# Decoder layer: selective scan, masked cross-attention and ternary quantized feed-forward

A Trainium2 kernel in Tile, and a series of changes to it. Each change is traced through the code, then its result is given.

The kernel runs one decoder layer per batch b. The steps are input projection and convolution (`prep`), a selective scan on VectorE (`scan`), gating, output projection and two-pass masked cross-attention (`attn`), and a quantized feed-forward block (`ffn`). All steps are events on one heap keyed by a trace clock. Batch b is offset by `T = b * NSL`, which is 32 per batch, so neighbouring batches interleave. `chain` serialises the PSUM tags `lg`, `mm` and `sc` (1, 1 and 3 banks): it books `free[tag]` for `dur` and requeues a taker that comes too early. Dependencies and slot releases follow the order in which events are traced, and `tc.manual_schedule` keeps SP and Pool in that order.

## The inputs

The reference program's inputs, by name, type and shape:

~~~text
x: float32 [16, 256, 512]
ctx_2048: float32 [16, 256, 512]
mask_Bx1x2048_fk1: float32 [16, 1, 512]
L0_attn_W_in_states: float32 [1024, 512]
L0_attn_W_in_gates: float32 [1024, 512]
L0_attn_conv_w: float32 [1024, 4]
L0_attn_conv_b: float32 [1024]
L0_attn_W_dt: float32 [128, 1024]
L0_attn_W_b: float32 [16, 1024]
L0_attn_W_c: float32 [16, 1024]
L0_attn_W_dtproj: float32 [1024, 128]
L0_attn_b_dtproj: float32 [1024]
L0_attn_A_log: float32 [1024, 16]
L0_attn_D: float32 [1024]
L0_attn_W_out: float32 [512, 1024]
L0_xattn_Wq: float32 [256, 256]
L0_xattn_bq: float32 [256]
L0_xattn_Wk: float32 [256, 256]
L0_xattn_bk: float32 [256]
L0_xattn_Wv: float32 [256, 256]
L0_xattn_bv: float32 [256]
L0_ffn_w_gate_up: float32 [4096, 512]
L0_ffn_w_down: float32 [512, 2048]
~~~

## The kernel

This version passes the check below.

~~~python
import heapq
from contextlib import ExitStack
import concourse.bass as bass
import concourse.tile as tile
from concourse import mybir
from concourse.masks import make_identity
from concourse._compat import with_exitstack
F32 = mybir.dt.float32
F32R = mybir.dt.float32r
BF16 = mybir.dt.bfloat16
FP8 = mybir.dt.float8e4
AF = mybir.ActivationFunctionType
ALU = mybir.AluOpType
AX = mybir.AxisListType
PSUM = bass.MemoryType.PSUM
DRAM = bass.MemoryType.DRAM
P = 128
L = 256
H = 512
DI = 1024
NS = 16
NDT = DI // P
NH = 16
HD = 16
F = 2048
G = 2
NEG = 1000000.0
DSC = 0.25
MAGIC = 12582912.0
LN_EPS = 1e-5
Q_EPS = 1e-5
RM = 6 * HD
RX = RM + 9
KR = RX + 3
UB = 4
BANKS = {"lg": 1, "mm": 1, "sc": 3}
VW = HD + 1
NB4 = 4
DB = P // NB4
HB = 6
PTB = 2
QKB = 4
WB = 2
DRB = 4
NSL = 32
PREP = -23.0
WSTAT, WQ0, WQ1 = -21.0, 2.0, 2.0
SOFT = -9.3
GATE = (21.4, 23.2, 27.6, 31.4)
OUTP = (25.2, 34.2)
ATT = 40.4
GLEAD = 4.0
WLEAD = (15.0, 7.0)
SLAG = 8
NORM = 82.5
FFN = 91.0
@with_exitstack
def decoder_kernel(ctx, tc, x, xT, ctx_in, mask, winT, wdtT, wbcT, wdpT, woutT, dvec, wqkvT, bqk, bv, wguT, wdnT, out):
    nc = tc.nc
    NB = x.shape[0]
    cp = ctx.enter_context(tc.tile_pool(name="const", bufs=1))
    mp = ctx.enter_context(tc.tile_pool(name="mamba", bufs=1))
    ap_ = ctx.enter_context(tc.tile_pool(name="attn", bufs=1))
    ps = ctx.enter_context(tc.tile_pool(name="ps", bufs=1, space=PSUM))
    dr = ctx.enter_context(tc.tile_pool(name="dram", bufs=1, space=DRAM))
    uid = [0]
    def nm(s):
        uid[0] += 1
        return f"{s}_{uid[0]}"
    def after(later, earlier, sync=False):
        k = mybir.DependencyClass.Sync if sync else mybir.DependencyClass.NoSync
        tc.add_manual_dep(later.ins, earlier.ins.name, mybir.DependencyInfo(k, mybir.DependencyReason.DATA), reason="order")
    def const(shape, dt, s):
        return cp.tile(shape, dt, tag=s, name=s)
    def mt(tag, shape, bufs, dt=F32):
        return mp.tile(shape, dt, tag=tag, name=nm(tag), bufs=bufs)
    def at(tag, shape, bufs, dt=F32):
        return ap_.tile(shape, dt, tag=tag, name=nm(tag), bufs=bufs)
    def qf(shape, dt=F32):
        return ap_.tile(shape, dt, tag="qf", name=nm("qf"), bufs=2)
    heap = []
    now = [0.0]
    def at_time(t, f):
        uid[0] += 1
        heapq.heappush(heap, (t, uid[0], f))
    def defer(dt, f):
        at_time(now[0] + dt, f)
    def wload(src, tag="wr", bufs=3, dt=F32):
        w = mp.tile(list(src.shape), dt, tag=tag, name=nm(tag), bufs=bufs)
        nc.sync.dma_start(out=w, in_=src)
        return w
    def mm_ps(shape, t):
        return ps.tile(shape, F32, tag=t, name=nm(t), bufs=BANKS[t])
    free = {t: [-1e9] * n for t, n in BANKS.items()}
    def chain(t, stages, tag=None, dur=0.0, n=1):
        def go():
            if tag:
                f = free[tag]
                wait = max(f[:n])
                if wait > now[0] + 1e-6:
                    at_time(wait, go)
                    return
                free[tag] = f[n:] + [now[0] + dur] * n
            for dt, fn in stages:
                if dt:
                    defer(dt, fn)
                else:
                    fn()
        at_time(t, go)
    ident = const([P, P], F32, "ident")
    make_identity(nc, ident)
    dv = const([P, NDT, 23], F32, "dv")
    nc.sync.dma_start(out=dv, in_=dvec)
    cw = const([P, NDT, 5], F32, "cw")
    nc.vector.tensor_scalar(cw, dv[:, :, 0:5], 0.5, None, ALU.mult)
    mhalf = const([P, 2], F32, "mhalf")
    nc.vector.memset(mhalf, -0.5)
    nmag = const([P, 1], F32, "nmag")
    nc.vector.memset(nmag, -MAGIC)
    pmag = const([P, 1], F32, "pmag")
    nc.vector.memset(pmag, MAGIC)
    sel = const([P, DB], F32, "sel")
    nc.vector.tensor_reduce(sel, ident.rearrange("p (d n) -> p d n", n=NB4), AX.X, ALU.add)
    place = const([P, NB4], F32, "place")
    nc.vector.tensor_reduce(place, ident.rearrange("p (d n) -> p n d", n=NB4), AX.X, ALU.add)
    al = mt("ts", [P, NDT, NS], 1)
    nc.scalar.activation(al, dv[:, :, 7:23], AF.Exp)
    A = const([P, NDT, NB4, NS // NB4], F32, "A")
    for g in range(NB4):
        rep = mt("s", [P, DB, NB4], 3)
        nc.vector.tensor_copy(rep, ident[:, DB * g : DB * g + DB].unsqueeze(2).broadcast_to([P, DB, NB4]))
        p = mm_ps([P, NDT, NB4, NS // NB4], "lg")
        nc.tensor.matmul(
            p.rearrange("p t n j -> p (t n j)"), rep.rearrange("p d n -> p (d n)"), al.rearrange("p t s -> p (t s)"), start=True, stop=True
        )
        nc.vector.tensor_scalar(A[:, :, g, :], p[:, :, 0, :], place[:, 0:1], -1.0, ALU.mult, ALU.mult)
        for n in range(1, NB4):
            t = mt("tmp", [P, NDT, NS // NB4], 2)
            nc.vector.tensor_scalar(t, p[:, :, n, :], place[:, n : n + 1], -1.0, ALU.mult, ALU.mult)
            nc.vector.tensor_tensor(A[:, :, g, :], A[:, :, g, :], t, ALU.add)
    dA_t = []
    for i in range(2):
        t = ps.tile([P, 2, L], F32, tag=f"dA{i}", name=f"dA{i}", bufs=1)
        nc.vector.memset(t[:, :, 0:1], 0.0)
        dA_t.append(t)
    dA_i = [0]
    av_t = ps.tile([P, 2, L], F32, tag="av", name="av", bufs=1)
    avl = [None]
    vaug_f = const([P, 4, NH * VW + 16], F32, "vaug")
    nc.gpsimd.memset(vaug_f, 1.0)
    vaug = vaug_f[:, :, : NH * VW].rearrange("p s (h v) -> p s h v", v=VW)
    sqk_t = [dr.tile([NH, RM, 2, H], BF16, tag=f"sqk{i}", name=f"sqk{i}") for i in range(2)]
    mrow = dr.tile([NB, KR - RM, 2, H], BF16, tag="mrow", name="mrow")
    ident_b = const([P, P], BF16, "ident_b")
    nc.vector.tensor_copy(ident_b, ident)
    wdt_t = const([P, NDT, P], F32, "wdt")
    wbc_t = const([P, NDT, 2 * NS], F32, "wbc")
    wqkv_t = const([P, 2, 768], F32, "wqkv")
    def setup_weights():
        nc.sync.dma_start(out=wdt_t, in_=wdtT)
        nc.sync.dma_start(out=wbc_t, in_=wbcT)
    bqk_t = const([P, 2, 2], F32, "bqk")
    bv_t = const([P, 256], F32, "bvt")
    def setup_mask():
        nc.sync.dma_start(out=wqkv_t, in_=wqkvT)
        nc.sync.dma_start(out=bqk_t, in_=bqk)
        nc.sync.dma_start(out=bv_t, in_=bv.broadcast_to([P, 256]))
        msk = qf([NB, 2, H])[:, 0, :]
        nc.sync.dma_start(out=msk, in_=mask.rearrange("b o t -> (b o) t"))
        g = qf([NB, 2, H])[:, 0, :]
        nc.vector.tensor_scalar(g, msk, -1.0, NEG / DSC, ALU.add, ALU.mult)
        for src, rq, rk in ((msk, ((0, 3, 5), (1, 4), (2,)), None), (g, ((6,), (7,), (8,)), ((0, 1, 2), (3, 4), (5,)))):
            r = src
            for k in range(3):
                part = mt("tmp", [NB, 2, H], 2, BF16)[:, 0, :]
                nc.scalar.copy(part, r)
                for row in rq[k]:
                    nc.sync.dma_start(out=mrow[:, row, 0, :], in_=part)
                if rk is not None:
                    for row in rk[k]:
                        nc.sync.dma_start(out=mrow[:, row, 1, :], in_=part)
                if k < 2:
                    d = at("pT", [NB, G, H], PTB)[:, 0, :]
                    nc.vector.tensor_tensor(d, r, part, ALU.subtract)
                    r = d
        for k, v in ((0, 0.0), (1, 1.0)):
            c = mt("tmp", [NB, 2, H], 2, BF16)[:, 0, :]
            nc.vector.memset(c, v)
            for row in range(6 if k else 9, 12):
                nc.sync.dma_start(out=mrow[:, row, k, :], in_=c)
    gu_q = dr.tile([4, P, 2, 4 * 512], FP8, tag="gu_q", name="gu_q")
    dn_q = dr.tile([2, P, 2, 4 * 512], FP8, tag="dn_q", name="dn_q")
    wsc = const([P, 2], F32, "wsc")
    wiv = const([P, 2], F32, "wiv")
    wst = const([P, 24], F32, "wst")
    def w_load(j):
        c, r = divmod(j, 2)
        src = wguT[:, 2 * r : 2 * r + 2, c * 512 : (c + 1) * 512] if c < 8 else wdnT[:, (c - 8) * 4 + 2 * r : (c - 8) * 4 + 2 * r + 2, :]
        w = at("hq", [P, 2, 512], 4)
        nc.sync.dma_start(out=w, in_=src)
        return w
    def setup_w():
        W = {}
        def load(j):
            W[j] = w_load(j)
        def stat(j):
            nc.vector.tensor_reduce(wst[:, j : j + 1], W.pop(j), AX.XY, ALU.add, apply_absolute_value=True)
        def total():
            s2 = at("ws2", [P, 2], 1)
            nc.vector.tensor_reduce(s2[:, 0:1], wst[:, 0:16], AX.X, ALU.add)
            nc.vector.tensor_reduce(s2[:, 1:2], wst[:, 16:24], AX.X, ALU.add)
            pt = mm_ps([P, 512], "mm")
            ones = at("hq", [P, P], 4)
            nc.vector.memset(ones, 1.0)
            nc.tensor.matmul(pt[:, 0:2], ones, s2, start=True, stop=True)
            nc.vector.tensor_scalar(wsc[:, 0:1], pt[:, 0:1], 1.0 / (2 * F * H), Q_EPS, ALU.mult, ALU.max)
            nc.vector.tensor_scalar(wsc[:, 1:2], pt[:, 1:2], 1.0 / (F * H), Q_EPS, ALU.mult, ALU.max)
            nc.vector.reciprocal(wiv, wsc)
        def clip(j):
            w = W[j]
            k = 0 if j < 16 else 1
            nc.vector.tensor_scalar(w, w, wiv[:, k : k + 1], 1.0, ALU.mult, ALU.min)
            nc.vector.tensor_scalar(w, w, -1.0, MAGIC, ALU.max, ALU.add)
        def quant(j):
            c, r = divmod(j, 2)
            q = mt("fw", [P, 2, 512], 2, FP8)
            nc.scalar.activation(q, W.pop(j), AF.Identity, bias=nmag, saturate=False)
            dst = gu_q[c % 4][:, c // 4] if c < 8 else dn_q[(c - 8) // 2][:, c % 2]
            nc.sync.dma_start(out=dst[:, r * 1024 : (r + 1) * 1024], in_=q.rearrange("p a b -> p (a b)"))
        for j in range(24):
            t = WSTAT + 0.7 * j
            at_time(t - 1.3, lambda j=j: load(j))
            at_time(t, lambda j=j: stat(j))
            t = WQ0 + WQ1 * j
            at_time(t - 1.2, lambda j=j: load(j))
            at_time(t, lambda j=j: clip(j))
            at_time(t + 0.35, lambda j=j: quant(j))
        chain(WSTAT + 0.7 * 24 + 0.2, [(0, total)], "mm", 0.3)
    def layernorm(r, o, t):
        st = at("lst", [P, 2, 6], 2)
        mv = at("lmv", [P, 2, 2], 2)
        rs = at("lrs", [P, 2], 2)
        nb = at("lnb", [P, 2], 2)
        def stats(i):
            nc.vector.bn_stats(st[:, i, :], r[:, i, :])
            nc.vector.bn_aggr(mv[:, i, :], st[:, i, :])
        def small():
            nc.gpsimd.tensor_scalar(rs, mv[:, :, 1], LN_EPS, None, ALU.add)
            nc.gpsimd.tensor_tensor(rs, rs, mhalf, ALU.pow)
            nc.gpsimd.tensor_tensor(nb, mv[:, :, 0], rs, ALU.mult)
            nc.gpsimd.tensor_scalar(nb, nb, -1.0, None, ALU.mult)
        def scale(i):
            nc.scalar.activation(o[:, i, :], r[:, i, :], AF.Identity, bias=nb[:, i : i + 1], scale=rs[:, i : i + 1])
        for i in range(2):
            at_time(t + 0.2 * i, lambda i=i: stats(i))
            at_time(t + 1.0 + 0.2 * i, lambda i=i: scale(i))
        at_time(t + 0.5, small)
    S = [{} for _ in range(NB)]
    def xload(b):
        t = mt("xT", [P, 4, L], 2)
        nc.sync.dma_start(out=t, in_=xT[b].rearrange("(k p) l -> p k l", p=P))
        return t
    win_q, win_t, win_i = [], {}, [0]
    def win_next():
        if win_i[0] < len(win_q):
            _, c0, key = win_q[win_i[0]]
            win_t[key] = wload(winT[:, :, c0 : c0 + 2 * P], "win", WB)
            win_i[0] += 1
    def win_use(ps_t, xt, key):
        project(ps_t, xt, win_t.pop(key))
        defer(0.1, win_next)
    def project(ps_t, xt, ws):
        for i in range(2):
            for k in range(4):
                nc.tensor.matmul(ps_t[:, i, :], ws[:, k, i * P : (i + 1) * P], xt[:, k, :], start=k == 0, stop=k == 3)
    def prep(b):
        st = S[b]
        st["u"] = [None, None]
        T = b * NSL
        def load():
            st["xT"] = xload(b)
        def inproj(d0, t):
            V = {}
            win_q.append((t, d0 * P, (b, d0)))
            def mult():
                V["hs"] = mm_ps([P, 2, L], "lg")
                win_use(V["hs"], st["xT"], (b, d0))
            def first(i):
                if i == 0:
                    V["z"] = mt("tmp", [P, 2, L], 2)
                d = d0 + i
                nc.scalar.activation(V["z"][:, i, :], V["hs"][:, i, :], AF.Identity, bias=cw[:, d, 4:5], scale=cw[:, d, 3:4])
            def conv(i, j):
                z, hs, d, s = V["z"], V["hs"], d0 + i, 3 - j
                nc.vector.scalar_tensor_tensor(
                    z[:, i, s:], hs[:, i, : L - s], cw[:, d, j : j + 1], z[:, i, s:], ALU.mult, ALU.add
                )
            def tanh():
                nc.scalar.activation(V["hs"], V["z"], AF.Tanh)
            def silu():
                if d0 % 4 == 0:
                    st["u"][d0 // 4] = mt("u", [P, 4, L], UB)
                u = st["u"][d0 // 4][:, d0 % 4 : d0 % 4 + 2, :]
                nc.vector.scalar_tensor_tensor(u, V["hs"], 1.0, V["z"], ALU.add, ALU.mult)
                if d0 == NDT - 2:
                    states()
            sg = [(0, mult), (1.75, tanh), (2.15, silu)]
            for i in range(2):
                sg.append((0.35 + 0.3 * i, lambda i=i: first(i)))
                for j in (2, 1, 0):
                    sg.append((0.7 + 0.5 * i + 0.15 * (2 - j), lambda i=i, j=j: conv(i, j)))
            chain(t, sg, "lg", 2.3)
        def dt_load():
            st["wdp"] = wload(wdpT, "wr", 1)
        def time_step():
            p = mm_ps([P, 512], "mm")
            for d in range(NDT):
                nc.tensor.matmul(p[:, :L], wdt_t[:, d, :], st["u"][d // 4][:, d % 4, :], start=d == 0, stop=d == NDT - 1)
            def store():
                st["ts"] = mt("ts", [P, L], 1)
                nc.scalar.copy(st["ts"], p[:, :L])
            defer(0.4, store)
        def bc():
            p2 = mm_ps([P, 512], "mm")
            for d in range(NDT):
                nc.tensor.matmul(p2[:32, :L], wbc_t[:, d, :], st["u"][d // 4][:, d % 4, :], start=d == 0, stop=d == NDT - 1)
            def store():
                bc = mt("bc", [32, L], 1)
                nc.scalar.copy(bc, p2[:32, :L])
                st["bcd"] = dr.tile([2 * NS, L], F32, tag="bcd", name=nm("bcd"), bufs=2)
                nc.scalar.dma_start(out=st["bcd"], in_=bc)
            defer(0.4, store)
        def bcast(k, o):
            t = mt(k, [P, NS // NB4, L], 2)
            src = st["bcd"][o : o + NS, :].rearrange("(n j) l -> n (j l)", n=NB4)
            nc.sync.dma_start(out=t, in_=src[None].broadcast_to([DB, NB4, NS // NB4 * L]))
            st[k] = t
        def softplus(hf, t):
            V = {}
            ds = (4 * hf, 4 * hf + 2)
            def mult(d):
                V["p", d] = mm_ps([P, 2, L], "mm")
                for i in range(2):
                    nc.tensor.matmul(V["p", d][:, i, :], st["wdp"][:, (d + i) * P : (d + i + 1) * P], st["ts"], start=True, stop=True)
            def bias(d):
                sp = mt("s", [P, 2, 2, L], 3)
                V["sp", d] = sp
                V["X", d], V["e", d] = sp[:, :, 0, :], sp[:, :, 1, :]
                for i in range(2):
                    nc.scalar.activation(V["X", d][:, i, :], V["p", d][:, i, :], AF.Identity, bias=dv[:, d + i, 6:7])
            def absv(d):
                nc.scalar.activation(V["e", d], V["X", d], AF.Abs)
                nc.scalar.activation(V["e", d], V["e", d], AF.Exp, scale=-1.0)
            def ln():
                V["ln"] = mt("s", [P, 2, 2, L], 3)
                for i, d in enumerate(ds):
                    nc.scalar.activation(V["ln"][:, i], V["e", d], AF.Ln, bias=1.0)
            def one(d):
                V["t"] = mm_ps([P, 2, L], "lg")
                nc.scalar.activation(V["t"], V["e", d], AF.Identity, bias=1.0)
            def rest(d):
                t, X, e = V["t"], V["X", d], V["e", d]
                nc.vector.scalar_tensor_tensor(t, t, 1.0, e, ALU.subtract, ALU.subtract)
                nc.vector.scalar_tensor_tensor(t, X, 0.0, t, ALU.max, ALU.subtract)
            def sums(d):
                t, e = V["t"], V["e", d]
                nc.vector.tensor_tensor(t, t, V["ln"][:, d // 2 % 2], ALU.add)
                nc.vector.tensor_tensor(e, t, st["u"][d // 4][:, d % 4 : d % 4 + 2, :], ALU.mult)
            def store(d):
                nc.scalar.copy(V["X", d], V["t"])
                if d == 0:
                    st["dtd"] = dr.tile([NDT, P, 2, L], F32, tag="dtd", name=nm("dtd"), bufs=3)
                q = st["dtd"][d : d + 2].rearrange("d p k l -> p d (k l)")
                nc.scalar.dma_start(out=q, in_=V["sp", d].rearrange("p d k l -> p d (k l)"))
            def two(d):
                sg = [(0, one), (0.25, rest), (0.6, sums), (0.9, store)]
                chain(now[0], [(dt, lambda f=f: f(d)) for dt, f in sg], "lg", 1.0)
            def lns():
                ln()
                for i, d in enumerate(ds):
                    at_time(now[0] + 0.3 + 1.1 * i, lambda d=d: two(d))
            def one_by_one(i):
                d = ds[i]
                sg = [(0, lambda: mult(d)), (0.45, lambda: bias(d)), (1.0, lambda: absv(d))]
                if i == 0:
                    sg.append((0.6, lambda: one_by_one(1)))
                else:
                    sg.append((1.5, lns))
                chain(now[0], sg, "mm", 0.6)
            at_time(t, lambda: one_by_one(0))
        at_time(T + PREP - 3, load)
        for d in range(0, NDT, 2):
            inproj(d, T + PREP + 3.25 * d / 2)
        def states():
            chain(now[0] + 0.3, [(0, time_step), (0.5, dt_load)], "mm", 0.5)
            chain(now[0] + 0.8, [(0, bc), (1.2, lambda: bcast("B", 0)), (2.0, lambda: bcast("C", NS))], "mm", 0.5)
        softplus(0, T + SOFT)
        softplus(1, T + SOFT + 9)
    def scan(b):
        st = S[b]
        H_ = {}
        def fetch(k):
            d, g = divmod(k, NB4)
            t = mt("dtr", [P, 2, L], DRB)
            src = st["dtd"][d, DB * g : DB * g + DB].rearrange("c k l -> c (k l)")
            nc.sync.dma_start(out=t, in_=src.unsqueeze(1).broadcast_to([DB, NB4, 2 * L]))
            st[("dtr", k)] = t
        def first(k):
            H_[k] = mt("h", [P, NS // NB4, L], HB)
            nc.gpsimd.tensor_tensor(H_[k], st["B"], st[("dtr", k)][:, None, 1].broadcast_to([P, NS // NB4, L]), ALU.mult)
        def decay(k, h2):
            d, g = divmod(k, NB4)
            for i in range(2):
                j = 2 * h2 + i
                nc.scalar.activation(dA_t[h2][:, i, 1:], st[("dtr", k)][:, 0, 1:], AF.Exp, scale=A[:, d, g, j : j + 1])
        def run(k, h2):
            seg = H_[k][:, 2 * h2 : 2 * h2 + 2, :].rearrange("p n l -> p (n l)")
            nc.vector.tensor_tensor_scan(seg, dA_t[h2].rearrange("p n l -> p (n l)"), seg, 0.0, ALU.mult, ALU.add)
        def weigh(k):
            st["hC"] = nc.gpsimd.tensor_tensor(H_[k], H_[k], st["C"], ALU.mult)
        def sums(d):
            st["red"] = red = mm_ps([P, 512], "mm")
            for j in range(NS // NB4):
                for g in range(NB4):
                    m = nc.tensor.matmul(
                        red[DB * g : DB * g + DB, :L], sel, H_[4 * d + g][:, j, :], start=j == 0, stop=j == NS // NB4 - 1, tile_position=(0, DB * g)
                    )
                    if j == 0 and g < NB4 - 1:
                        after(m, st["hC"], True)
        def skip(d):
            u = st["u"][d // 4][:, d % 4, :]
            nc.vector.scalar_tensor_tensor(u, u, dv[:, d, 5:6], st["red"][:, :L], ALU.mult, ALU.add)
        for k in range(NSL):
            t = b * NSL + k
            at_time(t - 3.85, lambda k=k: fetch(k))
            at_time(t - 0.75, lambda k=k: first(k))
            for h2 in range(2):
                at_time(t - 0.6 + 0.5 * h2, lambda k=k, h2=h2: decay(k, h2))
                at_time(t + 0.5 * h2, lambda k=k, h2=h2: run(k, h2))
            at_time(t + 0.8, lambda k=k: weigh(k))
            if k % NB4 == NB4 - 1:
                chain(t + 1.25, [(0, lambda k=k: sums(k // NB4)), (0.5, lambda k=k: skip(k // NB4))], "mm", 0.6)
    def attn(b):
        st = S[b]
        sqk = sqk_t[b % 2]
        T = b * NSL
        def load():
            st["ctx"] = wload(ctx_in[b].rearrange("(k p) t -> p k t", p=P), "wr", 1)
            st["ms"] = at("ms", [P, 4], 2)
            nc.sync.dma_start(out=st["ms"], in_=mask[b, 0].rearrange("(k p) -> p k", p=P))
            st["mb"] = at("mb", [P, H], 1)
            nc.sync.dma_start(out=st["mb"], in_=mask[b].broadcast_to([P, H]))
            st["so"] = dr.tile([NH, 2, 32, L], F32, tag="so", name=nm("so"), bufs=2)
            st["sr"] = dr.tile([NH, H], F32, tag="sr", name=nm("sr"), bufs=2)
        def qkproj(m, side, t):
            V = {}
            def mult():
                V["p"] = mm_ps([P, 512], "mm" if side == 0 else "lg")
                for k in range(2):
                    src = st["x1"] if side == 0 else st["ctx"]
                    nc.tensor.matmul(V["p"], wqkv_t[:, k, 256 * side + m * P : 256 * side + (m + 1) * P], src[:, k, :], start=k == 0, stop=k == 1)
            def bias():
                p = V["p"]
                nc.vector.scalar_tensor_tensor(p, p, bqk_t[:, m, side : side + 1], st["mb"], ALU.add, ALU.mult)
            def part(k):
                if k == 0:
                    V["t"] = qf([P, 4, H], BF16)
                nc.scalar.copy(V["t"][:, k, :], V["p"])
            def rest(k):
                o = V["p"] if k == 0 else V["t"][:, 2, :]
                nc.vector.tensor_tensor(o, V["p"], V["t"][:, k, :], ALU.subtract)
            def store(r0, n, k):
                dst = sqk[m * 8 : m * 8 + 8, :, side, :].rearrange("h (d s) t -> (h d) s t", s=6)[:, r0 : r0 + n, :]
                src = V["t"][:, 0:n, :] if side == 0 else V["t"][:, k : k + 1, :].broadcast_to([P, n, H])
                nc.sync.dma_start(out=dst, in_=src)
                if side == 0 and m == 1 and r0 == 0:
                    fetch(0)
            sg = [(0, mult), (0.3, bias), (0.45, lambda: part(0)), (0.6, lambda: rest(0)), (0.75, lambda: part(1)), (0.88, lambda: rest(1))]
            for r0, n, k in ((5, 1, 0), (3, 2, 0), (0, 3, 0)) if side == 0 else ((0, 3, 0), (3, 2, 1), (5, 1, 2)):
                sg.append((1.2, lambda r0=r0, n=n, k=k: store(r0, n, k)))
            chain(t, sg, "mm" if side == 0 else "lg", 1.0)
        def vproj(s, t):
            V = {}
            def mult():
                V["p"] = mm_ps([P, 256], "mm")
                for k in range(2):
                    nc.tensor.matmul(V["p"], st["ctx"][:, k, s * P : (s + 1) * P], wqkv_t[:, k, 512:768], start=k == 0, stop=k == 1)
            def add():
                nc.vector.tensor_tensor(
                    vaug[:, s, :, 0:HD], V["p"].rearrange("p (h d) -> p h d", h=NH), bv_t.rearrange("p (h d) -> p h d", h=NH), ALU.add
                )
            def scale():
                v = vaug[:, s, :, 0:HD]
                nc.scalar.mul(v, v, st["ms"][:, s : s + 1])
            chain(t, [(0, mult), (0.3, add), (0.55, scale)], "mm", 0.4)
        def gated(d0, t):
            V = {}
            def load():
                st["xTg"] = xload(b)
            def mult():
                V["g"] = mm_ps([P, 2, L], "lg")
                win_use(V["g"], st["xTg"], (b, DI + d0))
            def tanh():
                V["t"] = mt("tmp", [P, 2, L], 2)
                nc.scalar.activation(V["t"], V["g"], AF.Tanh, scale=0.5)
            def silu():
                nc.vector.scalar_tensor_tensor(V["g"], V["t"], 1.0, V["g"], ALU.add, ALU.mult)
            def gate():
                u = st["u"][d0 // 4][:, d0 % 4 : d0 % 4 + 2, :]
                nc.vector.scalar_tensor_tensor(u, u, 0.5, V["g"], ALU.mult, ALU.mult)
            win_q.append((t, DI + d0 * P, (b, DI + d0)))
            if d0 == 0:
                at_time(t - GLEAD, load)
            w = 1.2 if d0 < 6 else 2.5
            chain(t, [(0, mult), (0.65, tanh), (1.0, silu), (w, gate)], "lg", w + 0.15)
        def outproj_load():
            xn = at("xres", [P, 2, H], 3)
            nc.sync.dma_start(out=xn, in_=x[b].rearrange("(k p) h -> p k h", p=P))
            st["x1"] = xn
        def wout_load(hf):
            st[("wout", hf)] = wload(woutT[:, 4 * hf : 4 * hf + 4, :], "wout", 1)
        def outproj(hf, lt, t):
            V = {}
            def mult():
                V["p"] = mm_ps([P, 512], "mm")
                for i in range(4):
                    nc.tensor.matmul(V["p"], st["u"][hf][:, i, lt * P : (lt + 1) * P], st[("wout", hf)][:, i, :], start=i == 0, stop=i == 3)
            def add():
                nc.vector.tensor_tensor(st["x1"][:, lt, :], V["p"], st["x1"][:, lt, :], ALU.add)
            chain(t, [(0, mult), (0.45, add)], "mm", 0.6)
        def fetch(g):
            t = ap_.tile([KR, G, 2, H], BF16, tag="qk", name=nm("qk"), bufs=QKB)
            v = t.rearrange("r h s t -> r h (s t)")
            nc.sync.dma_start(out=v[RM:], in_=mrow[b].rearrange("r s t -> r (s t)")[:, None, :].broadcast_to([KR - RM, G, 2 * H]))
            nc.sync.dma_start(out=v[:RM], in_=sqk[G * g : G * g + G].rearrange("h r s t -> r h (s t)"))
            st[("QS", g)] = t
            st[("mx", g)] = at("mx", [P, G, 4], 3)
        def score(g, side, j, c):
            qk = st[("QS", g)]
            p = mm_ps([P, 512], "sc")
            nc.tensor.matmul(p, qk[:, j, side, c * P : (c + 1) * P], qk[:, j, 1 - side, :], start=True, stop=True)
            return p
        def maxima(g, t):
            V = {}
            def split():
                V["d"] = dr.tile([G, 3, 4, P], BF16, tag="mxd", name=nm("mxd"), bufs=3)
                mx = st[("mx", g)]
                V["l"] = ml = at("ml", [P, G, 3, 4], 2, BF16)
                for k in range(3):
                    nc.gpsimd.tensor_scalar(ml[:, :, k, :], mx, -1.0, None, ALU.mult)
                    if k < 2:
                        nc.gpsimd.tensor_tensor(mx, mx, ml[:, :, k, :], ALU.add)
            def flip():
                V["p"] = mm_ps([P, 512], "mm")
                nc.tensor.matmul(V["p"][: G * 12, :P], V["l"].rearrange("p a b c -> p (a b c)"), ident_b, start=True, stop=True)
            def store():
                m = at("mhl", [G * 12, P], 2, BF16)
                nc.scalar.copy(m, V["p"][: G * 12, :P])
                nc.scalar.dma_start(out=V["d"].rearrange("h r c p -> (h r c) p"), in_=m)
            def load():
                nc.sync.dma_start(out=st[("QS", g)][RX:KR, :, 0, :], in_=V["d"].rearrange("h r c p -> r h (c p)"))
            at_time(t, split)
            chain(t + 0.4, [(0, flip), (0.25, store), (0.9, load)], "mm", 0.4)
        def first_pass(g, c, t):
            V = {}
            def mult():
                V["p"] = [score(g, 0, j, c) for j in range(G)]
            def top():
                for j in range(G):
                    nc.vector.tensor_reduce(st[("mx", g)][:, j, c : c + 1], V["p"][j], AX.X, ALU.max)
            chain(t, [(0, mult), (0.22, top)], "sc", 0.4, 2)
        def second_pass(g, c, t):
            V = {}
            def mult():
                V["p"] = [score(g, 1, j, c) for j in range(G)]
            def exp():
                V["e"] = at("pT", [P, G, H], PTB)
                for j in range(G):
                    V["x"] = nc.scalar.activation(V["e"][:, j, :], V["p"][j], AF.Exp, scale=DSC)
            def values():
                av = av_t[:, g % 2, :]
                for j in range(G):
                    for t in range(2):
                        k = 2 * j + t
                        c0 = (G * g + j) * VW
                        m = nc.tensor.matmul(
                            av[32 * k : 32 * k + 32, :],
                            vaug_f[:, c, c0 : c0 + 32],
                            V["e"][:, j, t * L : (t + 1) * L],
                            start=c == 0,
                            stop=c == 3,
                            tile_position=(0, 32 * k),
                        )
                        if j < G - 1:
                            after(m, V["x"], True)
            def store():
                o = at("o", [P, L], 2)
                nc.scalar.copy(o, av_t[:, g % 2, :])
                dst = st["so"][G * g : G * g + G].rearrange("h t r l -> (h t r) l")
                nc.scalar.dma_start(out=dst, in_=o)
            sg = [(0, mult), (0.15, exp), (0.6, values)]
            if c == 3:
                sg.append((0.9, store))
            chain(t + 0.5, sg, "sc", 0.4, 2)
        def norm_sums():
            mr = at("mr", [P, 64], 2)
            nc.sync.dma_start(out=mr, in_=mask[b, 0].rearrange("(a e) -> a e", a=8)[None].broadcast_to([16, 8, 64]))
            st["mr"] = mr
            st["sm"] = at("sm", [P, 64], 1)
            nc.sync.dma_start(out=st["sm"], in_=st["so"][:, :, HD, :].rearrange("h t (a e) -> (h t) a e", a=4))
            st["no"] = []
            for m in range(2):
                n = qf([P, 2, H])
                for t in range(2):
                    nc.sync.dma_start(out=n[:, 0, t * L : (t + 1) * L], in_=st["so"][8 * m : 8 * m + 8, t, 0:HD, :])
                st["no"].append(n)
        def norm_scale():
            rc = at("rc", [P, 64], 1)
            nc.vector.reciprocal(rc, st["sm"])
            nc.gpsimd.tensor_tensor(rc, rc, st["mr"], ALU.mult)
            defer(0.3, lambda: nc.sync.dma_start(out=st["sr"].rearrange("h (a e) -> (h a) e", a=8), in_=rc))
        def norm_load():
            for m in range(2):
                nc.sync.dma_start(out=st["no"][m][:, 1, :], in_=st["sr"][8 * m : 8 * m + 8, :][:, None, :].broadcast_to([8, HD, H]))
        def norm(m):
            x1 = st["x1"]
            oc, rb = (st["no"][m][:, k, :] for k in range(2))
            nc.gpsimd.tensor_tensor(oc, oc, rb, ALU.mult)
            nc.gpsimd.tensor_tensor(x1[:, m, :], oc, x1[:, m, :], ALU.add)
        def norm_end():
            layernorm(st["x1"], st["x1"], now[0])
            st["x2"] = st["x1"]
        for i in range(4):
            gated(2 * i, T + GATE[i])
        for hf in range(2):
            at_time(T + OUTP[hf] - WLEAD[hf], lambda hf=hf: wout_load(hf))
            for lt in range(2):
                outproj(hf, lt, T + OUTP[hf] + 0.7 * lt)
        at_time(T + OUTP[0] - 3, outproj_load)
        at_time(T + OUTP[1] - 1, load)
        for m in range(2):
            qkproj(m, 1, T + OUTP[1] + 1.2 + 1.05 * m)
            qkproj(m, 0, T + 37.4 + 0.6 * m)
        at_time(T + OUTP[1] + 1.3, lambda: layernorm(st["x1"], st["x1"], now[0]))
        for g in range(NH // G):
            if g:
                at_time(T + ATT + 4 * g - 3.6, lambda g=g: fetch(g))
            for c in range(4):
                t = T + ATT + 4 * g + c
                first_pass(g, c, t)
                second_pass(g, c, t + SLAG)
            maxima(g, T + ATT + 4 * g + 4.0)
        for s in range(4):
            vproj(s, T + ATT + SLAG - 1.6 + s)
        for dt, f in (
            (0.9, norm_sums), (1.9, norm_scale), (2.9, norm_load), (4.0, lambda: norm(0)), (4.5, lambda: norm(1)), (5.2, norm_end),
        ):
            at_time(T + NORM + dt, f)
    def ffn(b):
        st = S[b]
        T = b * NSL + FFN
        def quant_in(k):
            x2 = st["x2"]
            if k == 0:
                st["ax"], st["rx"] = at("fax", [P, 2], 1), at("frx", [P, 2], 1)
                nc.vector.tensor_reduce(st["ax"], x2, AX.X, ALU.max, apply_absolute_value=True)
            ax, rx = st["ax"], st["rx"]
            if k == 1:
                nc.gpsimd.tensor_scalar(ax, ax, Q_EPS, None, ALU.max)
                cc = at("fcc", [P, 2], 2)
                nc.gpsimd.tensor_scalar(cc, ax, wsc[:, 0:1], 1.0 / 127.0, ALU.mult, ALU.mult)
                hc = at("fhc", [P, 2], 2)
                nc.gpsimd.tensor_scalar(hc, cc, 0.5, None, ALU.mult)
                c2 = at("fc2", [P, 2], 2)
                nc.gpsimd.tensor_tensor(c2, hc, cc, ALU.mult)
                st["hc"], st["c2"] = hc, c2
            if k == 2:
                nc.vector.reciprocal(rx, ax)
                nc.vector.tensor_scalar(rx, rx, 127.0, None, ALU.mult)
            if k == 3:
                st["xq"] = mt("s", [P, 2, H], 3)
                for t in range(2):
                    nc.scalar.activation(st["xq"][:, t, :], x2[:, t, :], AF.Identity, bias=pmag, scale=rx[:, t : t + 1])
                st["xqT"] = at("xqT", [P, 4, L], 1, BF16)
        def flip_in(k):
            p = mm_ps([P, 512], "sc")
            for t in range(2):
                nc.tensor.transpose(p[:, t * P : (t + 1) * P], st["xq"][:, t, k * P : (k + 1) * P], ident)
            defer(0.25, lambda: nc.scalar.activation(st["xqT"][:, k, :], p[:, :L], AF.Identity, bias=nmag))
        def up_load(c):
            st[("wu", c)] = wload(gu_q[c].rearrange("p k (a b) -> p k a b", a=4), "fw", 2, FP8)
        def up(t, c, t0):
            V = {}
            def mult(k):
                V[k] = mm_ps([P, 512], "sc")
                for i in range(4):
                    nc.tensor.matmul(V[k], st["xqT"][:, i, t * P : (t + 1) * P], st[("wu", c)][:, k, i, :], start=i == 0, stop=i == 3)
            def tanh():
                if c == 0 and t == 0:
                    st["hq"] = [[None, None], [None, None]]
                if c % 2 == 0:
                    st["hq"][t][c // 2] = at("hq", [P, 2, 512], 4)
                V["h"] = st["hq"][t][c // 2][:, c % 2, :]
                nc.scalar.activation(V["h"], V[0], AF.Tanh, scale=st["hc"][:, t : t + 1])
            def silu():
                nc.vector.scalar_tensor_tensor(V["h"], V["h"], 1.0, V[0], ALU.add, ALU.mult)
            def prod():
                nc.vector.tensor_tensor(V["h"], V["h"], V[1], ALU.mult)
            chain(t0, [(0, lambda: mult(0)), (0.3, tanh), (0.5, silu)], "sc", 0.65)
            chain(t0 + 0.45, [(0, lambda: mult(1)), (0.4, prod)], "sc", 0.55)
        def quant_h(t, k):
            if k < 2:
                if k == 0:
                    st[("am2", t)] = at("fam2", [P, 2], 2)
                nc.vector.tensor_reduce(st[("am2", t)][:, k : k + 1], st["hq"][t][k], AX.XY, ALU.max, apply_absolute_value=True)
            if k == 2:
                am = at("fam", [P, 1], 1)
                nc.vector.tensor_reduce(am, st[("am2", t)], AX.X, ALU.max)
                c2 = st["c2"][:, t : t + 1]
                nc.vector.tensor_scalar(am, am, c2, Q_EPS, ALU.mult, ALU.max)
                sh = at("fsh", [P, 1], 2)
                nc.vector.reciprocal(sh, am)
                nc.vector.tensor_scalar(sh, sh, c2, 127.0, ALU.mult, ALU.mult)
                od = at("fod", [P, 1], 2)
                nc.vector.tensor_scalar(od, am, wsc[:, 1:2], 1.0 / 127.0, ALU.mult, ALU.mult)
                st[("od", t)], st[("sh", t)] = od, sh
            if k > 2:
                hb = st["hq"][t][k - 3]
                nc.scalar.activation(hb, hb, AF.Identity, bias=pmag, scale=st[("sh", t)])
        def flip(t, q):
            if q == 0:
                st[("hT", t)] = mt("s", [P, 16, P], 3, BF16)
            p = mm_ps([P, 512], "sc")
            for i in range(4):
                nc.tensor.transpose(p[:, i * P : (i + 1) * P], st["hq"][t][q // 2][:, q % 2, i * P : (i + 1) * P], ident)
            dst = st[("hT", t)][:, 4 * q : 4 * q + 4, :].rearrange("p a b -> p (a b)")
            defer(0.3, lambda: nc.scalar.activation(dst, p, AF.Identity, bias=nmag))
        def down_load(q):
            st[("wd", q)] = wload(dn_q[q].rearrange("p k (a b) -> p (k a) b", a=4), "fw", 2, FP8)
        def down(t):
            hT = st[("hT", t)]
            p = mm_ps([P, 512], "lg")
            for q in range(4):
                for i in range(4):
                    nc.tensor.matmul(p, hT[:, 4 * q + i, :], st[("wd", q // 2)][:, q % 2 * 4 + i, :], start=q + i == 0, stop=q == 3 and i == 3)
            def add():
                x2 = st["x2"]
                nc.vector.scalar_tensor_tensor(x2[:, t, :], p, st[("od", t)], x2[:, t, :], ALU.mult, ALU.add)
                if t == 1:
                    defer(0.3, fin)
            defer(0.8, add)
        def fin():
            layernorm(st["x2"], st["x2"], now[0])
            defer(1.8, lambda: nc.sync.dma_start(out=out[b].rearrange("(k p) h -> p k h", p=P), in_=st["x2"]))
        for k, dt in enumerate((0, 0.4, 0.8, 1.1)):
            at_time(T + dt, lambda k=k: quant_in(k))
        for k in range(4):
            chain(T + 1.6 + 0.5 * k, [(0, lambda k=k: flip_in(k))], "sc", 0.4)
            at_time(T + 4 + 2.5 * k - (2.0 if k < 2 else 2.4), lambda k=k: up_load(k))
            for t in range(2):
                up(t, k, T + 4 + 2.5 * k + 1.25 * t)
        E = T + 14
        for q in range(2):
            at_time(E + 0.2 * q, lambda q=q: down_load(q))
        for t in range(2):
            for k, dt in enumerate((0, 0.25, 0.5, 0.8, 1.05)):
                at_time(E + 2.2 * t + dt, lambda t=t, k=k: quant_h(t, k))
            for q in range(4):
                chain(E + 1.1 + 2.2 * t + 0.45 * q, [(0, lambda t=t, q=q: flip(t, q))], "sc", 0.45)
        chain(E + 3.3, [(0, lambda: down(0))], "lg", 1.0)
        chain(E + 5.5, [(0, lambda: down(1))], "lg", 1.0)
    at_time(PREP - 1, setup_weights)
    at_time(2.0, setup_mask)
    setup_w()
    for b in range(NB):
        prep(b)
        scan(b)
        attn(b)
        ffn(b)
    win_q.sort()
    for i in range(WB):
        at_time(PREP - 3 + 0.1 * i, win_next)
    with tc.manual_schedule(engines={mybir.EngineType.SP,mybir.EngineType.Pool}):
        while heap:
            now[0], _, f = heapq.heappop(heap)
            f()
def _layout(v):
    import numpy as np
    def tile_k(w):
        k, m = w.shape
        return np.ascontiguousarray(w.reshape(k // P, P, m).transpose(1, 0, 2))
    x = v["x"]
    win = np.concatenate([v["L0_attn_W_in_states"], v["L0_attn_W_in_gates"]], 0)
    wbc = np.concatenate([v["L0_attn_W_b"], v["L0_attn_W_c"]], 0)
    dvec = np.concatenate(
        [
            v["L0_attn_conv_w"],
            v["L0_attn_conv_b"][:, None],
            v["L0_attn_D"][:, None],
            v["L0_attn_b_dtproj"][:, None],
            v["L0_attn_A_log"],
        ],
        1,
    )
    wqkv = np.concatenate([v["L0_xattn_Wq"], v["L0_xattn_Wk"], v["L0_xattn_Wv"]], 0)
    bqk = np.stack([v["L0_xattn_bq"].reshape(2, P).T, v["L0_xattn_bk"].reshape(2, P).T], 2)
    return [
        ("x", x),
        ("xT", x.transpose(0, 2, 1)),
        ("ctx", v["ctx_2048"]),
        ("mask", v["mask_Bx1x2048_fk1"]),
        ("winT", tile_k(win.T)),
        ("wdtT", tile_k(v["L0_attn_W_dt"].T)),
        ("wbcT", tile_k(wbc.T)),
        ("wdpT", v["L0_attn_W_dtproj"].T),
        ("woutT", tile_k(v["L0_attn_W_out"].T)),
        ("dvec", tile_k(dvec)),
        ("wqkvT", tile_k(wqkv.T)),
        ("bqk", bqk),
        ("bv", v["L0_xattn_bv"][None, :]),
        ("wguT", tile_k(v["L0_ffn_w_gate_up"].T)),
        ("wdnT", tile_k(v["L0_ffn_w_down"].T)),
    ]
def _build(v):
    import numpy as np
    import concourse.bacc as bacc
    nc = bacc.Bacc("TRN2", target_bir_lowering=False, num_devices=1)
    arrays, args = {}, []
    for name, a in _layout(v):
        a = np.ascontiguousarray(a)
        arrays[f"in_{name}"] = a
        args.append(nc.dram_tensor(f"in_{name}", a.shape, mybir.dt.from_np(a.dtype), kind="ExternalInput").ap())
    args.append(nc.dram_tensor("out_0", v["x"].shape, F32, kind="ExternalOutput").ap())
    with tile.TileContext(nc, schedule_with_timeline_sim=True) as tc:
        decoder_kernel(tc, *args)
    return nc, arrays
def kernel(**inputs):
    import numpy as np
    from concourse.bass_utils import run_bass_kernel_spmd
    v = {k: np.asarray(a) for k, a in inputs.items()}
    nc, arrays = _build(v)
    r = run_bass_kernel_spmd(nc, [arrays], core_ids=[0])
    return r.results[0]["out_0"]
~~~

## The check

Each version is built for the chip and then run in the instruction-level simulator with its race detector on. The run must end, and the outputs must be finite and agree with the reference within bounds. A version can fail by a data race (a PSUM bank conflict among them), a semaphore race, a deadlock, NaN or inf, wrong values, a read of memory that it has not written, or a refusal by the build. The simulator fills memory that was never written with NaN and refuses most reads of bytes that still belong to an earlier tile. Tile gives a tile its slot at its first write; tiles of one tag take their slots in the order in which the code first writes them, while other ready work may be reordered; a deadlock over slots is found when the kernel is built.

## Change 1, to the kernel above

~~~diff
--- before.py
+++ after.py
@@ -767,8 +767,8 @@
                 at_time(E + 2.2 * t + dt, lambda t=t, k=k: quant_h(t, k))
             for q in range(4):
                 chain(E + 1.1 + 2.2 * t + 0.45 * q, [(0, lambda t=t, q=q: flip(t, q))], "sc", 0.45)
-        chain(E + 3.3, [(0, lambda: down(0))], "lg", 1.0)
-        chain(E + 5.5, [(0, lambda: down(1))], "lg", 1.0)
+        chain(E + 3.3, [(0, lambda: down(0))], "lg", 1.3)
+        chain(E + 5.5, [(0, lambda: down(1))], "lg", 1.3)
     at_time(PREP - 1, setup_weights)
     at_time(2.0, setup_mask)
     setup_w()
@@ -780,7 +780,7 @@
     win_q.sort()
     for i in range(WB):
         at_time(PREP - 3 + 0.1 * i, win_next)
-    with tc.manual_schedule(engines={mybir.EngineType.SP,mybir.EngineType.Pool}):
+    with tc.manual_schedule():
         while heap:
             now[0], _, f = heapq.heappop(heap)
             f()
~~~

The change places every engine, rather than only SP and Pool, under `tc.manual_schedule`, and lengthens each `down` hold on `lg` to 1.3. Two things are to be checked: whether the traced order puts the last access of each tile before the next first write to its slot, and whether `states()` still gets `st["ts"]` and `st["wdp"]` traced before `softplus(0)` uses them.

`chain` sets `free[tag]` to `now[0] + dur` and requeues later takers until then. Each chain's last access to a PSUM tile of the tag it books lies below its `dur`: 2.15 against 2.3 in `inproj`, 0.88 against 1.0 in `qkproj`, 0.8 against 1.3 in `down`. The narrow SBUF tags agree. `fetch(k)` takes a `dtr` slot at k − 3.85, after `decay(k - 4, 1)` at k − 4.1. `first(4d + 6)` takes an `h` slot at 4d + 5.25, after `sums(d)`, clocked for 4d + 4.25. Every release wait points back in the trace, as each engine's own order does, so no circle can close.

From b = 4 on, `down(0)` and `down(1)` of batch b − 4 hold `lg` from T − 17.45 to T − 14.85. The last two `inproj` calls then start at T − 14.85 and T − 12.55. The last `silu` is traced at T − 10.4, `time_step` at T − 10.1, its `store` at T − 9.7 and `dt_load` at T − 9.6. `softplus(0)` is clocked for T − 9.3. For b < 4 `silu` falls at T − 11.1, so both tiles are traced earlier still.

Verdict: it passes the check.

Result: the version passed the check.

## Change 2, on top of change 1

~~~diff
--- before.py
+++ after.py
@@ -748,7 +748,7 @@
                 nc.vector.scalar_tensor_tensor(x2[:, t, :], p, st[("od", t)], x2[:, t, :], ALU.mult, ALU.add)
                 if t == 1:
                     defer(0.3, fin)
-            defer(0.8, add)
+            defer(1.1, add)
         def fin():
             layernorm(st["x2"], st["x2"], now[0])
             defer(1.8, lambda: nc.sync.dma_start(out=out[b].rearrange("(k p) h -> p k h", p=P), in_=st["x2"]))
@@ -780,7 +780,7 @@
     win_q.sort()
     for i in range(WB):
         at_time(PREP - 3 + 0.1 * i, win_next)
-    with tc.manual_schedule():
+    with tc.manual_schedule(engines={mybir.EngineType.SP,mybir.EngineType.Pool}):
         while heap:
             now[0], _, f = heapq.heappop(heap)
             f()
~~~

The change defers the `add` in `down` by 1.1 instead of 0.8 and limits `tc.manual_schedule` to SP and Pool again. Two things are to be checked: whether `add` reads `p` before the next `lg` tile is written, and whether `fin`'s layernorm and output DMA finish with `st["x2"]` before its `xres` slot is taken again.

`down` takes `p` from `lg` under a hold that is 1.3 in the version it starts from. With its start at s, the sixteen matmuls are traced at s and `add` at s + 1.1, and `chain` requeues every other `lg` taker until s + 1.3. `BANKS["lg"]` is 1, so the next `lg` tile's first write is traced after `add`. That write waits for `add` as a recorded reader, also with PE and DVE left to the scheduler.

`down(1)` of batch b is wanted at T + 110.5. Where batch b + 4 exists, its `inproj` frees `lg` at T + 110.55 and `down(0)` holds it to T + 111.85, so `down(1)` starts there. `add` follows at T + 112.95 and `fin` at T + 113.25. The layernorm scales at `fin` + 1.0 and + 1.2, and the output DMA is traced at T + 115.05. `xres` has 3 slots, so the slot passes to `outproj_load` of batch b + 3, at T + 96 + 22.2 = T + 118.2. SP keeps that order, and the load waits for the output DMA that reads the old tile.

Verdict: it passes the check.

Result: the version passed the check.

## Change 3, on top of change 2

~~~diff
--- before.py
+++ after.py
@@ -48,7 +48,7 @@
 SOFT = -9.3
 GATE = (21.4, 23.2, 27.6, 31.4)
 OUTP = (25.2, 34.2)
-ATT = 40.4
+ATT = 41.0
 GLEAD = 4.0
 WLEAD = (15.0, 7.0)
 SLAG = 8
@@ -302,8 +302,6 @@
                     st["u"][d0 // 4] = mt("u", [P, 4, L], UB)
                 u = st["u"][d0 // 4][:, d0 % 4 : d0 % 4 + 2, :]
                 nc.vector.scalar_tensor_tensor(u, V["hs"], 1.0, V["z"], ALU.add, ALU.mult)
-                if d0 == NDT - 2:
-                    states()
             sg = [(0, mult), (1.75, tanh), (2.15, silu)]
             for i in range(2):
                 sg.append((0.35 + 0.3 * i, lambda i=i: first(i)))
@@ -391,9 +389,10 @@
         at_time(T + PREP - 3, load)
         for d in range(0, NDT, 2):
             inproj(d, T + PREP + 3.25 * d / 2)
-        def states():
-            chain(now[0] + 0.3, [(0, time_step), (0.5, dt_load)], "mm", 0.5)
-            chain(now[0] + 0.8, [(0, bc), (1.2, lambda: bcast("B", 0)), (2.0, lambda: bcast("C", NS))], "mm", 0.5)
+        t = PREP + 3.25 * 3 + 2.6
+        chain(T + t, [(0, time_step)], "mm", 0.5)
+        chain(T + t + 0.5, [(0, bc), (1.2, lambda: bcast("B", 0)), (2.0, lambda: bcast("C", NS))], "mm", 0.5)
+        at_time(T + t + 0.5, dt_load)
         softplus(0, T + SOFT)
         softplus(1, T + SOFT + 9)
     def scan(b):
@@ -455,16 +454,15 @@
         def qkproj(m, side, t):
             V = {}
             def mult():
-                V["p"] = mm_ps([P, 512], "mm" if side == 0 else "lg")
+                V["p"] = mm_ps([P, 512], "mm")
                 for k in range(2):
                     src = st["x1"] if side == 0 else st["ctx"]
                     nc.tensor.matmul(V["p"], wqkv_t[:, k, 256 * side + m * P : 256 * side + (m + 1) * P], src[:, k, :], start=k == 0, stop=k == 1)
+                V["t"] = qf([P, 4, H], BF16)
             def bias():
                 p = V["p"]
                 nc.vector.scalar_tensor_tensor(p, p, bqk_t[:, m, side : side + 1], st["mb"], ALU.add, ALU.mult)
             def part(k):
-                if k == 0:
-                    V["t"] = qf([P, 4, H], BF16)
                 nc.scalar.copy(V["t"][:, k, :], V["p"])
             def rest(k):
                 o = V["p"] if k == 0 else V["t"][:, 2, :]
@@ -473,12 +471,10 @@
                 dst = sqk[m * 8 : m * 8 + 8, :, side, :].rearrange("h (d s) t -> (h d) s t", s=6)[:, r0 : r0 + n, :]
                 src = V["t"][:, 0:n, :] if side == 0 else V["t"][:, k : k + 1, :].broadcast_to([P, n, H])
                 nc.sync.dma_start(out=dst, in_=src)
-                if side == 0 and m == 1 and r0 == 0:
-                    fetch(0)
             sg = [(0, mult), (0.3, bias), (0.45, lambda: part(0)), (0.6, lambda: rest(0)), (0.75, lambda: part(1)), (0.88, lambda: rest(1))]
             for r0, n, k in ((5, 1, 0), (3, 2, 0), (0, 3, 0)) if side == 0 else ((0, 3, 0), (3, 2, 1), (5, 1, 2)):
                 sg.append((1.2, lambda r0=r0, n=n, k=k: store(r0, n, k)))
-            chain(t, sg, "mm" if side == 0 else "lg", 1.0)
+            chain(t, sg, "mm", 1.0)
         def vproj(s, t):
             V = {}
             def mult():
@@ -639,12 +635,11 @@
         at_time(T + OUTP[0] - 3, outproj_load)
         at_time(T + OUTP[1] - 1, load)
         for m in range(2):
-            qkproj(m, 1, T + OUTP[1] + 1.2 + 1.05 * m)
-            qkproj(m, 0, T + 37.4 + 0.6 * m)
+            qkproj(m, 1, T + OUTP[1] + 2.4 + 0.7 * m)
+            qkproj(m, 0, T + ATT - 3.1 + 0.6 * m)
         at_time(T + OUTP[1] + 1.3, lambda: layernorm(st["x1"], st["x1"], now[0]))
         for g in range(NH // G):
-            if g:
-                at_time(T + ATT + 4 * g - 3.6, lambda g=g: fetch(g))
+            at_time(T + ATT + 4 * g - 1.0 if g == 0 else T + ATT + 4 * g - 3.6, lambda g=g: fetch(g))
             for c in range(4):
                 t = T + ATT + 4 * g + c
                 first_pass(g, c, t)
~~~

The change sets `ATT` to 41.0, starts `time_step`, `bc`, `dt_load` and `fetch(0)` at fixed times, and moves all `qkproj` work to `mm`. Two things are to be checked: whether the last `silu` has written `st["u"][1]` before `time_step` and `bc` are traced, and whether the `qkproj` stores into `sqk` that `fetch(0)` reads are traced before it.

The last `inproj` is asked for at T − 13.25, and its `silu` comes 2.15 later. For b < 4 that is T − 11.1, ahead of `time_step` at T − 10.65. From b = 4 on, two `down` holds of 1.3 push it to T − 10.4, so `time_step` reads `st["u"][1]` before its last two columns are written. That fault first arises at clock 128 − 10.65 = 117.35.

The other place is reached at clock 40.0, in batch 0, where `fetch(0)` is fixed at 41.0 − 1.0. All `qkproj` calls now share the single `mm` bank for 1.0 each. Batch 1's `sums(0)` holds it from 36.25 to 36.85, `qkproj(0, 1)` to 37.85 and `qkproj(1, 1)` to 38.85. `qkproj(0, 0)` starts there, and its `store` calls come 1.2 later, at 40.05.

SP keeps traced order, so the DMA from `sqk[G * g : G * g + G]` goes before those stores and has no side 0 writer to wait for. Side 0 of heads 0 and 1 in `sqk_t[0]` has never been written, and `fetch(0)` reads NaN from it.

Verdict: it produces NaN or inf.

Result: the version produced NaN or inf.

~~~text
NonfiniteError: sqk0_154 has 98304 nan elements, 50%
~~~

## Change 4, to the kernel above

~~~diff
--- before.py
+++ after.py
@@ -302,8 +302,6 @@
                     st["u"][d0 // 4] = mt("u", [P, 4, L], UB)
                 u = st["u"][d0 // 4][:, d0 % 4 : d0 % 4 + 2, :]
                 nc.vector.scalar_tensor_tensor(u, V["hs"], 1.0, V["z"], ALU.add, ALU.mult)
-                if d0 == NDT - 2:
-                    states()
             sg = [(0, mult), (1.75, tanh), (2.15, silu)]
             for i in range(2):
                 sg.append((0.35 + 0.3 * i, lambda i=i: first(i)))
@@ -391,9 +389,10 @@
         at_time(T + PREP - 3, load)
         for d in range(0, NDT, 2):
             inproj(d, T + PREP + 3.25 * d / 2)
-        def states():
-            chain(now[0] + 0.3, [(0, time_step), (0.5, dt_load)], "mm", 0.5)
-            chain(now[0] + 0.8, [(0, bc), (1.2, lambda: bcast("B", 0)), (2.0, lambda: bcast("C", NS))], "mm", 0.5)
+        t = PREP + 3.25 * 3 + 2.6
+        chain(T + t, [(0, time_step)], "mm", 0.5)
+        chain(T + t + 0.5, [(0, bc), (1.2, lambda: bcast("B", 0)), (2.0, lambda: bcast("C", NS))], "mm", 0.5)
+        at_time(T + t + 0.5, dt_load)
         softplus(0, T + SOFT)
         softplus(1, T + SOFT + 9)
     def scan(b):
~~~

The change removes `states()` and starts `time_step`, `bc` and `dt_load` at fixed times rather than from the last `silu`. Two things are to be checked: whether the `silu` of the last `inproj` is traced before `time_step` and `bc` read `st["u"][1]`, and whether `st["ts"]` and `st["wdp"]` are written before `softplus(0)` reads them.

The last `inproj` is asked for at T − 23 + 9.75 = T − 13.25, and `silu` follows its start by 2.15. For b < 4 that gives T − 11.1. From b = 4 on, the two `down` calls of batch b − 4 hold `lg` for 1.0 each, from T − 17.45 to T − 15.45. The third `inproj` then ends at T − 13.15 and the last starts there, so `silu` is traced at T − 11.0. `time_step` is fixed at T − 10.65 and `bc` at T − 10.15, so all four columns of `st["u"][1]` have their writers recorded before either read.

On `mm`, the `maxima` flip before them ends at T − 10.75, so `time_step` starts on its clock and its `store` writes `st["ts"]` at T − 10.25. `dt_load` is traced at T − 10.15. From b = 2 on, its `wr` slot was last read through `st["ctx"]` by `vproj` of batch b − 2, at T − 14.2. `bc` holds `mm` to T − 9.65. `softplus(0)` is clocked for T − 9.3, and its matmuls wait for both recorded writers.

Verdict: it passes the check.

Result: the version passed the check.

## Change 5, to the kernel above

~~~diff
--- before.py
+++ after.py
@@ -455,10 +455,11 @@
         def qkproj(m, side, t):
             V = {}
             def mult():
-                V["p"] = mm_ps([P, 512], "mm" if side == 0 else "lg")
+                V["p"] = mm_ps([P, 512], "mm")
                 for k in range(2):
                     src = st["x1"] if side == 0 else st["ctx"]
                     nc.tensor.matmul(V["p"], wqkv_t[:, k, 256 * side + m * P : 256 * side + (m + 1) * P], src[:, k, :], start=k == 0, stop=k == 1)
+                V["t"] = qf([P, 4, H], BF16)
             def bias():
                 p = V["p"]
                 nc.vector.scalar_tensor_tensor(p, p, bqk_t[:, m, side : side + 1], st["mb"], ALU.add, ALU.mult)
~~~

The change takes every `qkproj` PSUM tile from `mm`, leaving the side 1 `chain` on `lg`, and adds a `qf` call in `mult`. Two things are to be checked: whether side 1's `V["p"]` and neighbouring `mm` tiles can each be released without waiting on one another in a cycle, and whether the `qf` tile that `part(0)` replaces holds no slot.

`BANKS["mm"]` is 1 and side 1's `chain` still books `lg`. Side 1's matmuls can thus be traced inside a running `mm` chain, and an `mm` chain can start before side 1's `rest(1)`. The tile first written earlier keeps the bank, and the later one waits for its readers. The readers of `V["p"]` are `bias`, `part` and `rest`; they need `bqk_t`, `st["mb"]` and a `qf` tile, and no other `mm` tile. Readers in other chains, such as `skip`, need only their own tile and older operands. In all four calls `part(0)` follows `mult` by 0.45 and `store` by 1.2, so the two `qf` slots are taken in the order of the bank. Every wait points to an earlier tile, and PE, ACT and DVE lie outside the manual order, so no cycle forms.

The `qf` call in `mult` only names a tile. No instruction writes it before `part(0)` rebinds `V["t"]`, and every copy, subtraction and store uses the rebound tile. A slot is given at the first write, so the unwritten tile holds neither of the two.

Verdict: it passes the check.

Result: the version passed the check.

## Change 6, on top of change 4

~~~diff
--- before.py
+++ after.py
@@ -454,16 +454,15 @@
         def qkproj(m, side, t):
             V = {}
             def mult():
-                V["p"] = mm_ps([P, 512], "mm" if side == 0 else "lg")
+                V["p"] = mm_ps([P, 512], "mm")
                 for k in range(2):
                     src = st["x1"] if side == 0 else st["ctx"]
                     nc.tensor.matmul(V["p"], wqkv_t[:, k, 256 * side + m * P : 256 * side + (m + 1) * P], src[:, k, :], start=k == 0, stop=k == 1)
+                V["t"] = qf([P, 4, H], BF16)
             def bias():
                 p = V["p"]
                 nc.vector.scalar_tensor_tensor(p, p, bqk_t[:, m, side : side + 1], st["mb"], ALU.add, ALU.mult)
             def part(k):
-                if k == 0:
-                    V["t"] = qf([P, 4, H], BF16)
                 nc.scalar.copy(V["t"][:, k, :], V["p"])
             def rest(k):
                 o = V["p"] if k == 0 else V["t"][:, 2, :]
@@ -472,12 +471,10 @@
                 dst = sqk[m * 8 : m * 8 + 8, :, side, :].rearrange("h (d s) t -> (h d) s t", s=6)[:, r0 : r0 + n, :]
                 src = V["t"][:, 0:n, :] if side == 0 else V["t"][:, k : k + 1, :].broadcast_to([P, n, H])
                 nc.sync.dma_start(out=dst, in_=src)
-                if side == 0 and m == 1 and r0 == 0:
-                    fetch(0)
             sg = [(0, mult), (0.3, bias), (0.45, lambda: part(0)), (0.6, lambda: rest(0)), (0.75, lambda: part(1)), (0.88, lambda: rest(1))]
             for r0, n, k in ((5, 1, 0), (3, 2, 0), (0, 3, 0)) if side == 0 else ((0, 3, 0), (3, 2, 1), (5, 1, 2)):
                 sg.append((1.2, lambda r0=r0, n=n, k=k: store(r0, n, k)))
-            chain(t, sg, "mm" if side == 0 else "lg", 1.0)
+            chain(t, sg, "mm", 1.0)
         def vproj(s, t):
             V = {}
             def mult():
@@ -638,12 +635,11 @@
         at_time(T + OUTP[0] - 3, outproj_load)
         at_time(T + OUTP[1] - 1, load)
         for m in range(2):
-            qkproj(m, 1, T + OUTP[1] + 1.2 + 1.05 * m)
-            qkproj(m, 0, T + 37.4 + 0.6 * m)
+            qkproj(m, 1, T + OUTP[1] + 2.4 + 0.7 * m)
+            qkproj(m, 0, T + ATT - 3.1 + 0.6 * m)
         at_time(T + OUTP[1] + 1.3, lambda: layernorm(st["x1"], st["x1"], now[0]))
         for g in range(NH // G):
-            if g:
-                at_time(T + ATT + 4 * g - 3.6, lambda g=g: fetch(g))
+            at_time(T + ATT + 4 * g - 1.0 if g == 0 else T + ATT + 4 * g - 3.6, lambda g=g: fetch(g))
             for c in range(4):
                 t = T + ATT + 4 * g + c
                 first_pass(g, c, t)
@@ -747,7 +743,7 @@
                 nc.vector.scalar_tensor_tensor(x2[:, t, :], p, st[("od", t)], x2[:, t, :], ALU.mult, ALU.add)
                 if t == 1:
                     defer(0.3, fin)
-            defer(0.8, add)
+            defer(1.1, add)
         def fin():
             layernorm(st["x2"], st["x2"], now[0])
             defer(1.8, lambda: nc.sync.dma_start(out=out[b].rearrange("(k p) h -> p k h", p=P), in_=st["x2"]))
@@ -766,8 +762,8 @@
                 at_time(E + 2.2 * t + dt, lambda t=t, k=k: quant_h(t, k))
             for q in range(4):
                 chain(E + 1.1 + 2.2 * t + 0.45 * q, [(0, lambda t=t, q=q: flip(t, q))], "sc", 0.45)
-        chain(E + 3.3, [(0, lambda: down(0))], "lg", 1.0)
-        chain(E + 5.5, [(0, lambda: down(1))], "lg", 1.0)
+        chain(E + 3.3, [(0, lambda: down(0))], "lg", 1.3)
+        chain(E + 5.5, [(0, lambda: down(1))], "lg", 1.3)
     at_time(PREP - 1, setup_weights)
     at_time(2.0, setup_mask)
     setup_w()
~~~

The change moves all `qkproj` work to `mm` at new times, gives `fetch(0)` a fixed time, and lengthens `down`'s `add` delay and `lg` hold. Two things are to be checked: whether the `qkproj` stores into `sqk` are traced before the `fetch` that reads them, and whether the last `silu` still precedes the fixed-time `time_step` and `bc`.

Take b = 1, so T = 32 and `sqk` is `sqk_t[1]`. The `mm` tag has one bank, and each `qkproj` now holds it for 1.0. Batch 2's `sums(0)` has it from 68.25 to 68.85. `qkproj(0, 1)`, wanted at 68.6, holds it to 69.85, and the flip of batch 0's `maxima(6)`, wanted at 68.8, to 70.25. `qkproj(0, 0)` and `qkproj(1, 1)` are both wanted at 69.3, and whichever goes first starts at 70.25. A `store` comes 1.2 after its start, so none from `qkproj(0, 0)` is traced before 71.45.

`fetch(0)` is fixed at 32 + 40.4 − 1.0 = 71.4. SP keeps traced order, so this DMA goes ahead of those stores. Side 1 was stored at 70.05, but side 0 of heads 0 and 1 in `sqk_t[1]` was never written, and `fetch(0)` reads NaN from it.

The fixed-time `time_step` is a second fault. From b = 4 on, `down` holds of 1.3 delay the last `silu` to T − 10.4, past T − 10.65. That is clock 117.35, well after 71.4.

Verdict: it produces NaN or inf.

Result: the version produced NaN or inf.

~~~text
NonfiniteError: sqk1_155 has 98304 nan elements, 50%
~~~

## Change 7, to the kernel above

~~~diff
--- before.py
+++ after.py
@@ -48,7 +48,7 @@
 SOFT = -9.3
 GATE = (21.4, 23.2, 27.6, 31.4)
 OUTP = (25.2, 34.2)
-ATT = 40.4
+ATT = 41.0
 GLEAD = 4.0
 WLEAD = (15.0, 7.0)
 SLAG = 8
~~~

The change sets `ATT` to 41.0, so the attention passes, `maxima`, `vproj` and the later fetches start 0.6 later while `NORM` and `FFN` stay. Two things are to be checked: whether every `top` writing `st["mx"]` is traced before the `split` that reads it, and whether every `store` into `st["so"]` is traced before `norm_sums` reads it.

`first_pass(g, 3)` is asked for at T + 44 + 4g, and its `top` writes the last column of `st["mx"]` 0.22 later. `split` is at T + 45 + 4g, which leaves 0.78. On `sc` the two passes alternate every 0.5, each holding two of three banks for 0.4, so by themselves they never delay one another. Delays begin only with the `ffn` chains. Stepping `free["sc"]` through `up`, whose starts repeat every 2.5, gives a longest wait of 0.2. Each `top` is thus traced before its `split`. `fetch(0)` still follows the `store` of `qkproj(1, 0)`, at T + 40.0 when a `maxima` flip goes first at T + 37.4, so it precedes `first_pass(0, 0)` at T + 41.

The last `second_pass(7, 3)` starts at T + 41 + 31 + 8.5 = T + 80.5. The `ffn` flips of batch b − 1 are over by T + 78.1 and batch b's begin at T + 92.6, so nothing delays it. Its `store` into `st["so"]` is traced at T + 81.4. `norm_sums` is at T + 83.4, and its loads wait for every recorded store.

Verdict: it passes the check.

Result: the version passed the check.
